# A change to a kernel

A Trainium2 kernel in raw Bass. Each change is traced through the code before it is run; then its result is given, and at the end why.

## The inputs

The reference program's inputs, by name, type and shape:

~~~text
x: float32 [16, 256, 256]
ctx_1024: float32 [16, 256, 256]
mask_BxS2_if1: int32 [16, 256]
L0_attn_w_qkv: float32 [768, 256]
L0_attn_w_proj: float32 [256, 256]
L0_attn_q_norm_w: float32 [16]
L0_attn_k_norm_w: float32 [16]
L0_xattn_Wq: float32 [256, 256]
L0_xattn_Wk: float32 [256, 256]
L0_xattn_Wv: float32 [256, 256]
L0_xattn_Wo: float32 [256, 256]
L0_ffn_routing_token: float32 [256]
L0_ffn_gamma_l: float32 [256]
L0_ffn_w1_l: float32 [128, 256]
L0_ffn_b1_l: float32 [128]
L0_ffn_w2_l: float32 [256, 128]
L0_ffn_b2_l: float32 [256]
L0_ffn_gamma_h: float32 [256]
L0_ffn_w1_h: float32 [1024, 256]
L0_ffn_b1_h: float32 [1024]
L0_ffn_w2_h: float32 [256, 1024]
L0_ffn_b2_h: float32 [256]
~~~

## The kernel

This version passes the check below. Parts that the changes do not touch are left out, as marked.

~~~python
from contextlib import ExitStack
import numpy as np
import concourse.bass as bass
from concourse import mybir
B, T, D, H = 16, 256, 256, 16
HD = D // H
P = 128
TT = T // P
C = D // P
HC = P // HD
TERMS_Q = (0, 0, 0, 1, 1, 2)
TERMS_K = (0, 1, 2, 0, 1, 0)
NPROD = len(TERMS_Q) * HD
ROW_BIAS = NPROD
ROW_MAX = NPROD + 1
K_MAX = ROW_MAX
K_ALL = ROW_MAX + 3
VW = 32
HG = 4
NG = H // HG
FCH = 9
LIGHT = FCH - 1
BIG = -1e30
NORM_EPS, LN_EPS = 1e-6, 1e-5
def build(nc, io):
    f32, bf16, i32 = mybir.dt.float32, mybir.dt.bfloat16, mybir.dt.int32
    ALU, ACT, AX = mybir.AluOpType, mybir.ActivationFunctionType, mybir.AxisListType
    ctx = ExitStack()
    with ctx:
        def sb(name, shape, dt=f32):
            return ctx.enter_context(nc.sbuf_tensor(name, shape, dt))
        def sem(name):
            return ctx.enter_context(nc.semaphore(name))
# ... lines 34 to 45 left out
        xT = sb("xT", [P, C, T]); ctxT = sb("ctxT", [P, C, T]); x1T = sb("x1T", [P, C, T])
        xnT = sb("xnT", [P, C, T])
        x0 = sb("x0", [P, TT, D]); x1c = sb("x1c", [P, TT, D])
# ... lines 49 to 57 left out
        x2b = sb("x2b", [P, TT, D]); rr2 = sb("rr2", [P, TT]); ssm = sb("ssm", [P, TT])
# ... lines 59 to 62 left out
        va = [None] + [sb(f"va{a}", [P, TT, H, VW]) for a in (1, 2)]
        mx = [None] + [sb(f"mx{a}", [P, H, 3]) for a in (1, 2)]
        nm = [None] + [sb(f"nm{a}", [P, TT, H]) for a in (1, 2)]
        nr = [None] + [sb(f"nr{a}", [P, TT, H]) for a in (1, 2)]
        mp = [None] + [sb(f"mp{a}", [P, TT, 3, H], bf16) for a in (1, 2)]
        mT = [None] + [sb(f"mT{a}", [3 * H, T], bf16) for a in (1, 2)]
        pr = sb("pr", [P, 2 * HG, 3 * P])
        oT = [None] + [sb(f"oT{a}", [P, NG, T]) for a in (1, 2)]
        rden = [None] + [sb(f"rden{a}", [P, TT, H]) for a in (1, 2)]
        on = [None] + [sb(f"on{a}", [P, TT, D]) for a in (1, 2)]
        onT = [None] + [sb(f"onT{a}", [P, C, T]) for a in (1, 2)]
        g = sb("g", [P, FCH, T])
        nd = [None] + [[nc.dram_tensor(f"nd{a}{s}", [3, C, P, T], bf16) for s in "qk"] for a in (1, 2)]
        md = [None] + [nc.dram_tensor(f"md{a}", [3, H * T], bf16) for a in (1, 2)]
        kb = nc.dram_tensor("kb", [B, T], bf16)
        bank = [ctx.enter_context(nc.psum_tensor(f"bank{i}", [P, 512], f32)) for i in range(8)]
        bankb = [bk[:, :].bitcast(bf16) for bk in bank]
        FFN_BANK, OT_BANK = 7, 6
        MAX_BANK, TOK_BANK, DIM_BANK, PROJ_BANK = (None, 5, 3), (None, 2, 4), (None, 2, 2), (None, 6, 3)
        SPLIT_BANK = (None, (4, 5), (2, 3))
        def two(name):
            return [None, sem(name + "1"), sem(name + "2")]
        s_weights = sem("weights_loaded"); s_const = sem("consts_ready"); s_setup = sem("setup_step")
        s_kb = sem("keybias_stored"); s_pool = sem("pool_step")
        s_xT = sem("xT_loaded"); s_ctxT = sem("ctxT_loaded"); s_x0 = sem("x0_loaded")
        s_qk1 = sem("qk1_ready"); s_sq = sem("squares_ready"); s_ss = sem("dve_ss"); s_rr = sem("rr_ready"); s_ms = sem("meansq_ready")
        s_qn = sem("qn_ready"); s_rot = sem("pool_rot"); s_rope = sem("rope_ready")
        s_v = two("v_ready"); s_va = two("va_ready")
        s_nat = two("nat_ready"); s_hi = two("hi_ready"); s_rest = two("dve_rest"); s_mid = two("dve_mid")
        s_split = two("split_ready"); s_nd = [None] + [[sem(f"nat_stored{a}{s}") for s in "qk"] for a in (1, 2)]; s_stk = two("stack_loaded")
        s_s = two("scores_ready"); s_mx = two("max_ready"); s_nm = two("dve_nm"); s_mp = two("maxparts_ready")
        s_mt = two("maxT_ready"); s_mT = two("maxT_copied"); s_md = two("max_stored"); s_ml = two("max_loaded")
        s_st = two("scoresT_ready"); s_exp = two("exp_ready"); s_prob = two("probs_ready")
        s_pv = two("out_ready"); s_oT = two("outT_copied"); s_ott = two("outtok_ready")
        s_rd = two("dve_rden"); s_on = two("on_ready"); s_ont = two("onT_ready"); s_onT = two("onT_copied")
        s_o = [None, sem("proj1_ready"), sem("proj2_ready"), sem("ffn_ready")]
        s_y = [None] + [sem(f"dve_y{a}") for a in (1, 2, 3)]
# ... lines 100 to 104 left out
        s_x1t = sem("x1T_ready"); s_x1T = sem("x1T_copied")
        s_ss2 = sem("ss2_ready"); s_sc2 = sem("scale2_ready"); s_ssm = sem("ssm_ready"); s_xn = sem("xn_ready")
        s_xnt = sem("xnT_ready"); s_xnT = sem("xnT_copied"); s_x2b = sem("x2b_ready"); s_x1c = sem("x1c_ready"); s_new = sem("dve_newton")
        s_h = sem("hidden_ready"); s_g = sem("gelu_ready"); s_out = sem("out_stored")
        def wait(eng, s, value):
            if isinstance(value, int) and value <= 0:
                return
            eng.wait_ge(s, value)
        def wait_apart(eng, *waits):
            waits = [(s, v if isinstance(v, int) else eng.to_reg(v)) for s, v in waits]
            eng.wait_ge(s_const, 1)
            for s, value in waits:
                wait(eng, s, value)
        def live(b):
            return not isinstance(b, int) or 0 <= b < B
        def iterations(step, eng):
            for i in range(-1, 4):
                step(i)
            with eng.Fori(4, B - 2) as i:
                step(i)
            for i in range(B - 2, B + 3):
                step(i)
        block = ctx.enter_context(nc.Block())
        @block.sync
        def _(sp):
            def load(dst, src, s):
                sp.dma_start(dst, src).then_inc(s, 16)
# ... lines 132 to 147 left out
            def stacks(a, b):
                for nth, s in enumerate((None, (0, 1), (1, 0))[a]):
                    wait_apart(sp, (s_split[a], 2 * b + nth + 1))
                    wait_apart(sp, (s_stk[a], NSTK[a] * 16 * b))
                    load(nd[a][s].ap().rearrange("p c r t -> r (p c) t"),
                         nat[a][s][:, :, :].rearrange("r p (c t) -> r (p c) t", c=C), s_nd[a][s])
                wait_apart(sp, (s_pv[a], NG * b))
                if a == 2:
                    load(stk[2][1][ROW_BIAS:ROW_BIAS + 1, :, :],
# ... lines 157 to 162 left out
            def maxima(a, b):
                wait_apart(sp, (s_mT[a], b + 1))
                wait_apart(sp, (s_ml[a], 16 * b))
                load(md[a].ap().rearrange("p (h t) -> (p h) t", h=H), mT[a][:, :], s_md[a])
                wait_apart(sp, (s_md[a], 16 * (b + 1)))
                load(stk[a][0][ROW_MAX:ROW_MAX + 3, :, :], md[a].ap().rearrange("p (h t) -> p h t", h=H), s_ml[a])
            def tokens(dram, b):
                return dram[bass.ds(b, 1)].rearrange("o (t p) d -> p (o t) d", p=P)
            def dims(dram, b):
                return dram[bass.ds(b, 1)].rearrange("o (c p) t -> p (o c) t", p=P)
            NSTK = [0, 2 * len(TERMS_Q), 2 * len(TERMS_Q) + 1]
            def step(i):
                if live(i):
                    wait_apart(sp, (s_y[1], i))
                    load(x0[:, :, :], tokens(io["x"], i), s_x0)
                    maxima(1, i)
                if live(i - 1):
                    stacks(2, i - 1)
                if live(i):
                    wait_apart(sp, (s_v[2], i))
                    load(ctxT[:, :, :], dims(io["ctxT"], i), s_ctxT)
                if live(i - 3):
                    wait_apart(sp, (s_x[3], TT * (i - 2)))
                    load(tokens(io["out"], i - 3), xo[3][:, :, :], s_out)
                if live(i - 1):
                    maxima(2, i - 1)
                if live(i + 1):
                    stacks(1, i + 1)
                if live(i + 2):
                    wait_apart(sp, (s_v[1], i + 2))
                    load(xT[:, :, :], dims(io["xT"], i + 2), s_xT)
# ... lines 194 to 201 left out
        def _(pe):
            def mm(out, lhsT, rhs, start, stop, check=False):
                return nc.tensor.matmul(out, lhsT, rhs, start=start, stop=stop, skip_group_check=check)
            def tok_proj(out, src, t, w, lo, n):
                for c in range(C):
                    last = mm(out, src[:, c, t * P:(t + 1) * P], w[:, c, lo:lo + n], c == 0, c == C - 1)
                return last
            def dim_proj(out, w, lo, src):
                for c in range(C):
                    last = mm(out, w[:, c, lo:lo + P], src[:, c, :], c == 0, c == C - 1)
                return last
            def four_transposes(k, src):
                for c in range(C):
                    for t in range(TT):
                        last = nc.tensor.transpose(bank[k][:, c * T + t * P:c * T + (t + 1) * P],
                                                   src[:, t, c * P:(c + 1) * P], idf[:, :])
                return last
            def qk1(b):
                pe.wait_ge(s_xT, 16 * (b + 1))
                for t in range(TT):
                    tok_proj(bank[(1, 4)[t]][:, :], xT, t, wqk1, 0, 2 * D).then_inc(s_qk1, 1)
            def v1(b):
                for t in range(TT):
                    last = tok_proj(bank[0][:, t * D:(t + 1) * D], xT, t, wv1, 0, D)
                last.then_inc(s_v[1], 1)
            def transpose_x1(b):
                pe.wait_ge(s_x[1], TT * (b + 1))
                four_transposes(6, xo[1]).then_inc(s_x1t, 1)
            def qkv2(b):
                pe.wait_ge(s_ctxT, 16 * (b + 1))
                wait(pe, s_y[2], b)
                for c in range(C):
                    last = dim_proj(bank[3][:, c * T:(c + 1) * T], wk2, c * P, ctxT)
                last.then_inc(s_nat[2], 1)
                for t in range(TT):
                    last = tok_proj(bank[0][:, t * D:(t + 1) * D], ctxT, t, wv2, 0, D)
                last.then_inc(s_v[2], 1)
                pe.wait_ge(s_x1T, b + 1)
                for c in range(C):
                    last = dim_proj(bank[2][:, c * T:(c + 1) * T], wq2, c * P, x1T)
                last.then_inc(s_nat[2], 1)
            def transpose_xn(b):
                pe.wait_ge(s_xn, TT * (b + 1))
                four_transposes(5, xn).then_inc(s_xnt, 1)
            def hidden(b, j):
                k = 4 + j % 2
                if j == 0:
                    pe.wait_ge(s_xnT, b + 1)
                    if live(b + 3):
                        pe.wait_ge(s_qn, TT * (b + 4))
                elif j >= 2:
                    pe.wait_ge(s_g, FCH * b + j - 1)
                dim_proj(bank[k][:, 0:T], w1, j * P, xnT).then_inc(s_h, 1)
            def transpose_qk1(b):
                pe.wait_ge(s_rope, TT * (b + 1))
                wait(pe, s_g, FCH * (b - 2))
                for s in range(2):
                    four_transposes(4 + s, qr[:, :, s * D:(s + 1) * D]).then_inc(s_nat[1], 1)
            def scores(a, b, h):
                if h == 0:
                    pe.wait_ge(s_stk[a], 16 * (12 if a == 1 else 13) * (b + 1))
                    pe.wait_ge(s_va[a], b + 1)
                if h == 1 and a == 2 and live(b + 2):
                    pe.wait_ge(s_qn, TT * (b + 2) + 1)
                if h >= 2:
                    pe.wait_ge(s_mx[a], H * b + h - 1)
                k = h % 2
                q, kk = stk[a]
                blocks = bank[k][:, 0:3 * P].rearrange("p (k t) -> p k t", k=3)
                mm(blocks[:, 0:3:2, :], idb[:, :], cmask[:, :, :], True, False, True)
                mm(bank[k][:, 0:P], q[0:K_MAX, h, 0:P], kk[0:K_MAX, h, 0:P], False, False, True)
                mm(bank[k][:, P:3 * P], q[0:K_MAX, h, P:T], kk[0:K_MAX, h, :], False, True, True).then_inc(s_s[a], 1)
            def transpose_max(a, b):
                wait_apart(pe, (s_mp[a], b + 1))
                for t in range(TT):
                    last = nc.tensor.transpose(bankb[MAX_BANK[a]][0:3 * H, t * P:(t + 1) * P], mp[a][:, t, :, :], idb[:, :])
                last.then_inc(s_mt[a], 1)
            def scores_t(a, b, h):
                if h == 0:
                    pe.wait_ge(s_ml[a], 16 * (b + 1))
                    if a == 1:
                        wait(pe, s_rest[2], 2 * b)
                k = 2 + h % 2
                if h >= 2:
                    pe.wait_ge(s_exp[a], H * b + h - 1)
                q, kk = stk[a]
                mm(bank[k][:, 0:T], kk[0:K_ALL, h, 0:P], q[0:K_ALL, h, :], True, True)
                mm(bank[k][:, T:3 * P], kk[0:K_ALL, h, P:T], q[0:K_ALL, h, P:T], True, True).then_inc(s_st[a], 1)
            def values(a, b, gr):
                pe.wait_ge(s_prob[a], H * b + HG * (gr + 1))
                if gr == 0 and a == 2 and live(b + 1):
                    pe.wait_ge(s_y[1], b + 2)
                if gr > 0:
                    pe.wait_ge(s_oT[a], NG * b + gr)
                for key in range(2):
                    for j in range(HG):
                        h = HG * gr + j
                        out = bank[OT_BANK][VW * j:VW * (j + 1), :]
                        if key == 0:
                            mm(out[:, 0:T], va[a][:, 0, h, :], pr[:, h % (2 * HG), 0:T], True, False, True)
                        else:
                            last = mm(out[:, P:T], va[a][:, 1, h, :], pr[:, h % (2 * HG), T:3 * P], False, True, True)
                last.then_inc(s_pv[a], 1)
            def out_tokens(a, b):
                pe.wait_ge(s_oT[a], NG * (b + 1))
                for t in range(TT):
                    for gr in range(NG):
                        last = nc.tensor.transpose(bank[TOK_BANK[a] + t][:, gr * P:(gr + 1) * P],
                                                   oT[a][:, gr, t * P:(t + 1) * P], idf[:, :])
                    last.then_inc(s_ott[a], 1)
            def out_dims(a, b):
                pe.wait_ge(s_on[a], TT * (b + 1))
                four_transposes(DIM_BANK[a], on[a]).then_inc(s_ont[a], 1)
            def out_proj(a, b):
                pe.wait_ge(s_onT[a], b + 1)
                for t in range(TT):
                    last = tok_proj(bank[PROJ_BANK[a]][:, t * D:(t + 1) * D], onT[a], t, (None, wo1, wo2)[a], 0, D)
                last.then_inc(s_o[a], 1)
            def ffn_out(b, t, j):
                if t == 0 and j == 0:
                    wait(pe, s_y[3], b)
                if t == 0:
                    pe.wait_ge(s_g, FCH * b + j + 1)
                last = mm(bank[FFN_BANK][:, t * D:(t + 1) * D], g[:, j, t * P:(t + 1) * P], w2[:, j, :],
                          j == 0, j == FCH - 1)
                if t == TT - 1 and j == FCH - 1:
                    last.then_inc(s_o[3], 1)
            def phase(heads, others):
                for h in range(H + 1):
                    for other in others.get(h, []):
                        other()
                    if heads and h < H:
                        heads(h)
            def step(i):
                s, c, f, l = i, i - 1, i - 2, i - 3
                out2 = {2: [lambda: out_tokens(2, f)], 7: [lambda: out_dims(2, f)],
                        12: [lambda: out_proj(2, f)]} if live(f) else {}
                phase((lambda h: scores(1, s, h)) if live(s) else None, out2)
                if live(s):
                    transpose_max(1, s)
                if live(c):
                    transpose_x1(c)
                    qkv2(c)
                if live(i + 1):
                    qk1(i + 1)
                others = {}
                for j in range(FCH):
                    if live(l):
                        others.setdefault(2 * j if j < 8 else H - 1, []).append(lambda j=j: ffn_out(l, 1, j))
                if live(f):
                    others.setdefault(9, []).append(lambda: transpose_xn(f))
                if live(s):
                    for gr in range(NG):
                        others.setdefault(min(HG * gr + HG + 2, H), []).append(lambda gr=gr: values(1, s, gr))
                phase((lambda h: scores_t(1, s, h)) if live(s) else None, others)
                others = {}
                if live(s):
                    others = {3: [lambda: out_tokens(1, s)], 7: [lambda: out_dims(1, s)],
                              11: [lambda: out_proj(1, s)]}
                if live(f):
                    for j in range(FCH):
                        others.setdefault(1 + 3 * j // 2, []).append(lambda j=j: hidden(f, j))
                phase((lambda h: scores(2, c, h)) if live(c) else None, others)
                if live(c):
                    transpose_max(2, c)
                if live(i + 1):
                    transpose_qk1(i + 1)
                    v1(i + 1)
                others = {}
                if live(f):
                    for j in range(FCH):
                        others.setdefault(0 if j < 5 else 3 * (j - 5) + 1, []).append(lambda j=j: ffn_out(f, 0, j))
                if live(c):
                    for gr in range(NG):
                        others.setdefault(min(HG * gr + HG + 2, H), []).append(lambda gr=gr: values(2, c, gr))
                phase((lambda h: scores_t(2, c, h)) if live(c) else None, others)
            pe.wait_ge(s_weights, 16 * N_WEIGHTS)
            pe.wait_ge(s_const, 1)
            pe.wait_ge(s_setup, N_SETUP)
            iterations(step, pe)
        @block.scalar
        def _(act):
            def copy(out, in_):
                return nc.scalar.activation(out, in_, ACT.Copy)
            def copy_v(a, b):
                act.wait_ge(s_v[a], b + 1)
                wait(act, s_pv[a], NG * b)
                copy(va[a][:, :, :, 0:HD], bank[0][:, :].rearrange("p (t h d) -> p t h d", t=TT, h=H))\
                    .then_inc(s_va[a], 1)
            def copy_dims(dst, k):
                return copy(dst[:, :, :], bank[k][:, :].rearrange("p (c t) -> p c t", c=C))
            def copy_out(a, b):
                act.wait_ge(s_ont[a], b + 1)
                copy_dims(onT[a], DIM_BANK[a]).then_inc(s_onT[a], 1)
            def exponentials(a, b, h):
                act.wait_ge(s_st[a], H * b + h + 1)
                if h >= 2 * HG:
                    act.wait_ge(s_pv[a], NG * b + h // HG - 1)
                else:
                    if a == 1:
                        wait(act, s_pv[2], NG * (b - 1) - 1 + h // HG)
                    elif live(b + 1):
                        act.wait_ge(s_pv[1], NG * (b + 2) - 1 + h // HG)
                    else:
                        act.wait_ge(s_pv[2], NG * b - 1 + h // HG)
                nc.scalar.activation(pr[:, h % (2 * HG), :], bank[2 + h % 2][:, 0:3 * P], ACT.Exp, scale=HD ** -0.5)\
                    .then_inc(s_exp[a], 1)
            def step(i):
                s, c, f = i, i - 1, i - 2
                if live(f):
                    copy_out(2, f)
                if live(c):
                    act.wait_ge(s_x1t, c + 1)
                    wait(act, s_nat[2], 2 * c)
                    copy_dims(x1T, 6).then_inc(s_x1T, 1)
                    high_part(2, c, 1, 0)
                    copy_v(2, c)
                    high_part(2, c, 0, 1)
                if live(f):
                    norms(f)
                if live(i + 1):
                    b = i + 1
                    for t in range(TT):
                        act.wait_ge(s_qk1, TT * b + t + 1)
                        wait(act, s_ss, TT * b)
                        nc.scalar.activation(sq[:, t, :], bank[(1, 4)[t]][:, :], ACT.Square).then_inc(s_sq, 1)
                for h in range(H):
                    if h == 11 and live(f):
                        act.wait_ge(s_xnt, f + 1)
                        wait(act, s_h, FCH * f)
                        copy_dims(xnT, 5).then_inc(s_xnT, 1)
                    if live(s):
                        exponentials(1, s, h)
                for j in range(FCH):
                    if live(f):
                        act.wait_ge(s_h, FCH * f + j + 1)
                        if j == 0:
                            wait(act, s_o[3], f)
                        nc.scalar.activation(g[:, j, :], bank[4 + j % 2][:, 0:T], ACT.Gelu, bias=b1[:, j:j + 1])\
                            .then_inc(s_g, 1)
                    if j == 4 and live(s):
                        copy_out(1, s)
                if live(i + 1):
                    high_part(1, i + 1, 0, 0)
                    high_part(1, i + 1, 1, 1)
                    copy_v(1, i + 1)
                if live(c):
                    for h in range(H):
                        exponentials(2, c, h)
            def norms(b):
                wait(act, s_ssm, b)
                for t in range(TT):
                    act.wait_ge(s_x[2], TT * b + t + 1)
                    nc.scalar.activation(sq2[:, t, :], xo[2][:, t, :], ACT.Square,
                                         accum_out=ss2[:, t:t + 1]).then_inc(s_ss2, 1)
            def high_part(a, b, s, nth):
                act.wait_ge(s_nat[a], 2 * b + nth + 1)
                wait(act, s_nd[a][s], 16 * b)
                copy(nat[a][s][:, 0, :], bank[SPLIT_BANK[a][s]][:, :]).then_inc(s_hi[a], 1)
            act.wait_ge(s_weights, 16 * N_WEIGHTS)
            iterations(step, act)
        @block.vector
        def _(dve):
            V = nc.vector
            def split(a, b, s, nth):
                dve.wait_ge(s_hi[a], 2 * b + nth + 1)
                n = nat[a][s]
                V.tensor_tensor(rest[a][s][:, :], bank[SPLIT_BANK[a][s]][:, :], n[:, 0, :], ALU.subtract)\
                    .then_inc(s_rest[a], 1)
                dve.wait_ge(s_rest[a], 2 * b + nth + 1)
                V.tensor_copy(n[:, 1, :], rest[a][s][:, :]).then_inc(s_mid[a], 1)
                dve.wait_ge(s_mid[a], 2 * b + nth + 1)
                V.tensor_tensor(n[:, 2, :], rest[a][s][:, :], n[:, 1, :], ALU.subtract).then_inc(s_split[a], 1)
            def maxima(a, b, between):
                for h in range(H):
                    if h in between:
                        between[h]()
                    dve.wait_ge(s_s[a], H * b + h + 1)
                    V.tensor_reduce(mx[a][:, h, :], bank[h % 2][:, 0:3 * P].rearrange("p (k t) -> p k t", k=3),
                                    AX.X, ALU.max, negate=True).then_inc(s_mx[a], 1)
                dve.wait_ge(s_mx[a], H * (b + 1))
                V.tensor_copy(nm[a][:, 0, :], mx[a][:, :, 0])
                V.tensor_tensor(nm[a][:, 1, :], mx[a][:, :, 1], mx[a][:, :, 2], ALU.min).then_inc(s_nm[a], 1)
                dve.wait_ge(s_nm[a], 4 * b + 1)
                wait(dve, s_mt[a], b)
                V.tensor_copy(mp[a][:, :, 0, :], nm[a][:, :, :]).then_inc(s_nm[a], 1)
                dve.wait_ge(s_nm[a], 4 * b + 2)
                V.tensor_tensor(nr[a][:, :, :], nm[a][:, :, :], mp[a][:, :, 0, :], ALU.subtract).then_inc(s_nm[a], 1)
                dve.wait_ge(s_nm[a], 4 * b + 3)
                V.tensor_copy(mp[a][:, :, 1, :], nr[a][:, :, :]).then_inc(s_nm[a], 1)
                dve.wait_ge(s_nm[a], 4 * b + 4)
                V.tensor_tensor(mp[a][:, :, 2, :], nr[a][:, :, :], mp[a][:, :, 1, :], ALU.subtract).then_inc(s_mp[a], 1)
            def max_t(a, b):
                dve.wait_ge(s_mt[a], b + 1)
                wait(dve, s_md[a], 16 * b)
                V.tensor_copy(mT[a][:, :], bankb[MAX_BANK[a]][0:3 * H, 0:T]).then_inc(s_mT[a], 1)
            def out_t(a, b, gr):
                dve.wait_ge(s_pv[a], NG * b + gr + 1)
                wait(dve, s_ott[a], TT * b)
                V.tensor_copy(oT[a][:, gr, :], bank[OT_BANK][:, 0:T]).then_inc(s_oT[a], 1)
            def normalise_heads(a, b):
                for t in range(TT):
                    dve.wait_ge(s_ott[a], TT * b + t + 1)
                    o = bank[TOK_BANK[a] + t][:, :].rearrange("p (h w) -> p h w", w=VW)
                    V.reciprocal(rden[a][:, t, :], o[:, :, HD]).then_inc(s_rd[a], 1)
                    dve.wait_ge(s_rd[a], TT * b + t + 1)
                    wait(dve, s_ont[a], b)
                    V.tensor_tensor(on[a][:, t, :].rearrange("p (h d) -> p h d", d=HD), o[:, :, 0:HD],
                                    rden[a][:, t, :].rearrange("p (h o) -> p h o", o=1).to_broadcast([P, H, HD]),
                                    ALU.mult).then_inc(s_on[a], 1)
            def layer_norm(a, b, k, resid):
                dve.wait_ge(s_o[a], b + 1)
                wait(dve, s_x[a], TT * b)
                V.tensor_tensor(y[a][:, :, :], bank[k][:, :].rearrange("p (t d) -> p t d", t=TT), resid[:, :, :], ALU.add)\
                    .then_inc(s_y[a], 1)
                dve.wait_ge(s_y[a], b + 1)
                for t in range(TT):
                    V.bn_stats(st[a][:, t, :], y[a][:, t, :]).then_inc(s_bn[a], 1)
                for t in range(TT):
                    wait_apart(dve, (s_bn[a], TT * b + t + 1))
                    V.bn_aggr(mv[a][:, t, :], st[a][:, t, :]).then_inc(s_mv[a], 1)
                dve.wait_ge(s_mv[a], TT * (b + 1))
                wait(dve, s_rs[a], b)
                V.tensor_scalar(ve[a][:, :], mv[a][:, :, 1], LN_EPS, None, ALU.add).then_inc(s_ve[a], 1)
                dve.wait_ge(s_rs[a], b + 1)
                if a == 1:
                    wait(dve, s_x1t, b)
                    wait(dve, s_x1c, b)
                elif a == 2:
                    wait(dve, s_x2b, b)
                else:
                    wait(dve, s_out, 16 * b)
                for t in range(TT):
                    V.tensor_scalar(xo[a][:, t, :], y[a][:, t, :], mv[a][:, t, 0:1], rstd[a][:, t:t + 1],
                                    ALU.subtract, ALU.mult).then_inc(s_x[a], 1)
            def scale2(b):
                dve.wait_ge(s_ss2, TT * (b + 1))
                wait(dve, s_sc2, b)
                V.tensor_scalar(ssm[:, :], ss2[:, :], 1e-24, None, ALU.max).then_inc(s_ssm, 1)
                dve.wait_ge(s_sc2, b + 1)
                wait(dve, s_xnt, b)
                for t in range(TT):
                    V.tensor_scalar(xn[:, t, :], xo[2][:, t, :], rr2[:, t:t + 1], None, ALU.mult).then_inc(s_xn, 1)
            def scaled_qk(b):
                for t in range(TT):
                    dve.wait_ge(s_sq, TT * b + t + 1)
                    V.tensor_reduce(ss[:, t, :], sq[:, t, :].rearrange("p (h d) -> p h d", d=HD), AX.X, ALU.add)\
                        .then_inc(s_ss, 1)
                dve.wait_ge(s_ss, TT * (b + 1))
                n = NEWTON * b
                V.tensor_scalar(ms[:, :, :], ss[:, :, :], 1.0 / HD, NORM_EPS, ALU.mult, ALU.add).then_inc(s_new, 1)
                dve.wait_ge(s_new, n + 1)
                V.tensor_scalar(nt[:, :, :].bitcast(i32), ms[:, :, :].bitcast(i32), 1, None, ALU.logical_shift_right)\
                    .then_inc(s_new, 1)
                dve.wait_ge(s_new, n + 2)
                V.tensor_scalar(rr[:, :, :].bitcast(i32), nt[:, :, :].bitcast(i32), -1.0, float(0x5F3759DF),
                                ALU.mult, ALU.add).then_inc(s_new, 1)
                for k in range(3):
                    dve.wait_ge(s_new, n + 3 * k + 3)
                    V.tensor_tensor(nt[:, :, :], rr[:, :, :], rr[:, :, :], ALU.mult).then_inc(s_new, 1)
                    dve.wait_ge(s_new, n + 3 * k + 4)
                    V.scalar_tensor_tensor(out=nt[:, :, :], in0=ms[:, :, :], scalar=-0.5, in1=nt[:, :, :],
                                           op0=ALU.mult, op1=ALU.mult).then_inc(s_new, 1)
                    dve.wait_ge(s_new, n + 3 * k + 5)
                    V.scalar_tensor_tensor(out=rr[:, :, :], in0=nt[:, :, :], scalar=1.5, in1=rr[:, :, :],
                                           op0=ALU.add, op1=ALU.mult).then_inc(s_new, 1)
                dve.wait_ge(s_new, n + NEWTON)
                for t in range(TT):
                    wait(dve, s_rope, TT * b)
                    V.tensor_tensor(qn[:, t, :].rearrange("p (h d) -> p h d", d=HD),
                                    bank[(1, 4)[t]][:, :].rearrange("p (h d) -> p h d", d=HD),
                                    rr[:, t, :].rearrange("p (h o) -> p h o", o=1).to_broadcast([P, 2 * H, HD]),
                                    ALU.mult).then_inc(s_qn, 1)
            def step(i):
                s, c, f, l = i, i - 1, i - 2, i - 3
                if live(s):
                    maxima(1, s, {2: lambda: normalise_heads(2, f)} if live(f) else {})
                    max_t(1, s)
                elif live(f):
                    normalise_heads(2, f)
                if live(f):
                    dve.wait_ge(s_x1c, f + 1)
                    layer_norm(2, f, PROJ_BANK[2], x1c)
                if live(c):
                    split(2, c, 1, 0)
                if live(f):
                    scale2(f)
                if live(c):
                    split(2, c, 0, 1)
                if live(i + 1):
                    scaled_qk(i + 1)
                if live(s):
                    for gr in range(NG):
                        out_t(1, s, gr)
                if live(l):
                    dve.wait_ge(s_x2b, l + 1)
                    layer_norm(3, l, FFN_BANK, x2b)
                if live(c):
                    maxima(2, c, {3: lambda: normalise_heads(1, s)} if live(s) else {})
                    max_t(2, c)
                elif live(s):
                    normalise_heads(1, s)
                if live(i + 1):
                    split(1, i + 1, 0, 0)
                    split(1, i + 1, 1, 1)
                if live(s):
                    dve.wait_ge(s_x0, 16 * (s + 1))
                    layer_norm(1, s, PROJ_BANK[1], x0)
                if live(c):
                    for gr in range(NG):
                        out_t(2, c, gr)
            dve.wait_ge(s_kb, 16)
            V.tensor_copy(maskf[:, :], maski[:, :]).then_inc(s_setup, 1)
            dve.wait_ge(s_setup, 1)
            V.tensor_scalar(maskf[:, :], maskf[:, :], 0.0, None, ALU.is_equal).then_inc(s_setup, 1)
            dve.wait_ge(s_setup, 2)
            V.tensor_scalar(maskb[:, :], maskf[:, :], BIG, None, ALU.mult).then_inc(s_setup, 1)
            for a in (1, 2):
                for s in range(2):
                    V.memset(stk[a][s][ROW_BIAS:K_ALL, :, :], 1.0).then_inc(s_setup, 1)
# ... lines 622 to 630 left out
            for t in range(TT):
                for s in range(2):
# ... lines 633 to 635 left out
                    V.scalar_tensor_tensor(out=ropeS[:, t, s, 0:h2], in0=cs[:, t, 1, :], scalar=-1.0,
                                           in1=nw[:, s, h2:HD], op0=ALU.mult, op1=ALU.mult).then_inc(s_setup, 1)
                    V.tensor_tensor(ropeS[:, t, s, h2:HD], cs[:, t, 1, :], nw[:, s, 0:h2], ALU.mult).then_inc(s_setup, 1)
            iterations(step, dve)
        @block.gpsimd
        def _(pool):
            G = nc.gpsimd
            h2 = HD // 2
            def power(out, base, done, ready, b):
                pool.wait_ge(ready, b + 1)
                w = out.shape[-1]
                G.tensor_tensor(out, base, half_[:, 0, 0:w] if len(out.shape) == 2 else half_[:, :, :], ALU.pow)\
                    .then_inc(done, 1)
            def rotate(b):
                for t in range(TT):
                    n = TT * b + t
                    pool.wait_ge(s_qn, n + 1)
                    wait(pool, s_nat[1], 2 * b)
                    four = "p (s h f d) -> p s h f d"
                    qv = qn[:, t, :].rearrange(four, s=2, h=H, f=2)
                    rv = rot[:, t, :].rearrange(four, s=2, h=H, f=2)
                    for s in range(2):
# ... lines 658 to 660 left out
                        for half in range(2):
                            last = G.tensor_tensor(rv[:, s, :, half, :], qv[:, s, :, 1 - half, :],
                                                   ropeS[:, t, s:s + 1, half * h2:(half + 1) * h2]
                                                   .to_broadcast([P, H, h2]), ALU.mult)
                    last.then_inc(s_rot, 1)
                    pool.wait_ge(s_rot, n + 1)
                    G.tensor_tensor(qr[:, t, :], qr[:, t, :], rot[:, t, :], ALU.add).then_inc(s_rope, 1)
            def mask_probs(a, b):
                for h in range(H):
                    wait_apart(pool, (s_exp[a], H * b + h + 1))
                    slot = pr[:, h % (2 * HG), :].rearrange("p (k t) -> p k t", t=P)[:, 0:3:2, :]
                    G.affine_select(out=slot, in_=slot, compare_op=ALU.is_ge, fill=0.0, base=0,
                                    pattern=[[0, 2], [1, P]], channel_multiplier=-1).then_inc(s_prob[a], 1)
            def step(i):
                s, c, f, l = i, i - 1, i - 2, i - 3
                if live(f):
                    power(rstd[2][:, :], ve[2][:, :], s_rs[2], s_ve[2], f)
                    power(rr2[:, :], ssm[:, :], s_sc2, s_ssm, f)
                if live(c):
                    wait_apart(pool, (s_x[1], TT * (c + 1)), (s_y[2], c))
                    G.tensor_copy(x1c[:, :, :], xo[1][:, :, :]).then_inc(s_x1c, 1)
                if live(s):
                    mask_probs(1, s)
                if live(l):
                    power(rstd[3][:, :], ve[3][:, :], s_rs[3], s_ve[3], l)
                if live(i + 1):
                    rotate(i + 1)
                if live(f):
                    pool.wait_ge(s_x[2], TT * (f + 1))
                    wait(pool, s_y[3], f)
                    G.tensor_tensor(x2b[:, :, :], xo[2][:, :, :],
                                    b2sum[:, :].rearrange("p (o d) -> p o d", o=1).to_broadcast([P, TT, D]),
                                    ALU.add).then_inc(s_x2b, 1)
                if live(s):
                    power(rstd[1][:, :], ve[1][:, :], s_rs[1], s_ve[1], s)
                if live(c):
                    mask_probs(2, c)
# ... lines 698 to 702 left out
            for a in (1, 2):
                G.memset(va[a][:, :, :, :], 0.0).then_inc(s_pool, 1)
            pool.wait_ge(s_pool, 5)
            for m in (idf, idb):
                G.affine_select(out=m[:, :], in_=m[:, :], compare_op=ALU.not_equal, fill=1.0, base=0,
                                pattern=[[-1, P]], channel_multiplier=1)
            diag = cmask[:, :, :]
            G.affine_select(out=diag, in_=diag, compare_op=ALU.is_ge, fill=BIG, base=0,
                            pattern=[[0, 2], [-1, P]], channel_multiplier=1)
            for a in (1, 2):
                last = G.memset(va[a][:, :, :, HD:HD + 1], 1.0)
            last.then_inc(s_const, 1)
            pool.wait_ge(s_setup, N_SETUP)
            iterations(step, pool)
NEWTON = 3 + 3 * 3
N_WEIGHTS = 17
N_SETUP = 3 + 5 + 4 + 1 + TT * 2 * 4
def kernel(**inputs):
    import numpy as _np
    import concourse.bacc as _bacc
    from concourse import mybir as _mybir
    from concourse.bass_utils import run_bass_kernel_spmd as _run
    a = {k: _np.asarray(v) for k, v in inputs.items()}
    half = HD // 2
    freqs = _np.float32(32.0) ** (-_np.arange(0, HD, 2, dtype=_np.float32) / _np.float32(HD))
    angle = _np.arange(T, dtype=_np.float32)[:, None] * freqs[None, :].astype(_np.float32)
    arrays = {
        "x": a["x"], "xT": a["x"].transpose(0, 2, 1), "ctxT": a["ctx_1024"].transpose(0, 2, 1),
        "mask": a["mask_BxS2_if1"],
        "wqk1": a["L0_attn_w_qkv"][:2 * D].T, "wv1": a["L0_attn_w_qkv"][2 * D:].T, "wo1": a["L0_attn_w_proj"].T,
        "wq2": a["L0_xattn_Wq"], "wk2": a["L0_xattn_Wk"], "wv2": a["L0_xattn_Wv"], "wo2": a["L0_xattn_Wo"],
        "w1h": a["L0_ffn_w1_h"].T, "w1l": a["L0_ffn_w1_l"].T, "w2h": a["L0_ffn_w2_h"].T, "w2l": a["L0_ffn_w2_l"].T,
        "b1h": a["L0_ffn_b1_h"].reshape(FCH - 1, P).T, "b1l": a["L0_ffn_b1_l"].reshape(1, P).T,
# ... lines 736 to 742 left out
    for name, value in arrays.items():
        value = _np.ascontiguousarray(value)
        feed[f"in_{name}"] = value
        io[name] = nc.dram_tensor(f"in_{name}", value.shape, _mybir.dt.from_np(value.dtype), kind="ExternalInput").ap()
    io["out"] = nc.dram_tensor("out_x", (B, T, D), _mybir.dt.float32, kind="ExternalOutput").ap()
# ... lines 748 to 751 left out
~~~

## The check

Each version is built for the chip and then run in the instruction-level simulator with its race detector on. The run must end, and the outputs must be finite and agree with the reference within bounds. A version can fail by a data race, a semaphore race, a deadlock, NaN or inf, wrong values, a read of memory that it has not written, or a refusal by the build. The simulator fills memory that was never written with NaN and refuses most reads of bytes that still belong to an earlier tile.

## Change 1, to the kernel above

~~~diff
--- before.py
+++ after.py
@@ -78,7 +78,9 @@
         bank = [ctx.enter_context(nc.psum_tensor(f"bank{i}", [P, 512], f32)) for i in range(8)]
         bankb = [bk[:, :].bitcast(bf16) for bk in bank]
         FFN_BANK, OT_BANK = 7, 6
-        MAX_BANK, TOK_BANK, DIM_BANK, PROJ_BANK = (None, 5, 3), (None, 2, 4), (None, 2, 2), (None, 6, 3)
+        MAX_BANK, TOK_BANK, DIM_BANK, PROJ_BANK = (None, 5, 2), (None, 2, 4), (None, 2, 2), (None, 3, 3)
+        V_BANK = (None, 1, 0)
+        S_BANKS, ST_BANKS = (0, 1, 6), (2, 3, 0)
         SPLIT_BANK = (None, (4, 5), (2, 3))
         def two(name):
             return [None, sem(name + "1"), sem(name + "2")]
@@ -222,19 +224,22 @@
                     tok_proj(bank[(1, 4)[t]][:, :], xT, t, wqk1, 0, 2 * D).then_inc(s_qk1, 1)
             def v1(b):
                 for t in range(TT):
-                    last = tok_proj(bank[0][:, t * D:(t + 1) * D], xT, t, wv1, 0, D)
+                    last = tok_proj(bank[V_BANK[1]][:, t * D:(t + 1) * D], xT, t, wv1, 0, D)
                 last.then_inc(s_v[1], 1)
             def transpose_x1(b):
                 pe.wait_ge(s_x[1], TT * (b + 1))
+                if live(b + 1):
+                    pe.wait_ge(s_mx[1], H * (b + 2))
                 four_transposes(6, xo[1]).then_inc(s_x1t, 1)
-            def qkv2(b):
+            def k2(b):
                 pe.wait_ge(s_ctxT, 16 * (b + 1))
                 wait(pe, s_y[2], b)
                 for c in range(C):
                     last = dim_proj(bank[3][:, c * T:(c + 1) * T], wk2, c * P, ctxT)
                 last.then_inc(s_nat[2], 1)
-                for t in range(TT):
-                    last = tok_proj(bank[0][:, t * D:(t + 1) * D], ctxT, t, wv2, 0, D)
+            def vq2(b):
+                for t in range(TT):
+                    last = tok_proj(bank[V_BANK[2]][:, t * D:(t + 1) * D], ctxT, t, wv2, 0, D)
                 last.then_inc(s_v[2], 1)
                 pe.wait_ge(s_x1T, b + 1)
                 for c in range(C):
@@ -260,12 +265,15 @@
             def scores(a, b, h):
                 if h == 0:
                     pe.wait_ge(s_stk[a], 16 * (12 if a == 1 else 13) * (b + 1))
-                    pe.wait_ge(s_va[a], b + 1)
+                if h == 1 and a == 1:
+                    pe.wait_ge(s_va[1], b + 1)
                 if h == 1 and a == 2 and live(b + 2):
                     pe.wait_ge(s_qn, TT * (b + 2) + 1)
-                if h >= 2:
-                    pe.wait_ge(s_mx[a], H * b + h - 1)
-                k = h % 2
+                if h == 2 and live((b - 2, b + 1)[a - 1]):
+                    pe.wait_ge(s_oT[3 - a], NG * (b - 1, b + 2)[a - 1])
+                if h >= 3:
+                    pe.wait_ge(s_mx[a], H * b + h - 2)
+                k = S_BANKS[h % 3]
                 q, kk = stk[a]
                 blocks = bank[k][:, 0:3 * P].rearrange("p (k t) -> p k t", k=3)
                 mm(blocks[:, 0:3:2, :], idb[:, :], cmask[:, :, :], True, False, True)
@@ -281,16 +289,18 @@
                     pe.wait_ge(s_ml[a], 16 * (b + 1))
                     if a == 1:
                         wait(pe, s_rest[2], 2 * b)
-                k = 2 + h % 2
-                if h >= 2:
-                    pe.wait_ge(s_exp[a], H * b + h - 1)
+                if h == 1 and a == 2 and live(b + 1):
+                    pe.wait_ge(s_y[1], b + 2)
+                k = ST_BANKS[h % 3]
+                if h == 2 and a == 1:
+                    wait(pe, s_va[2], b)
+                if h >= 3:
+                    pe.wait_ge(s_exp[a], H * b + h - 2)
                 q, kk = stk[a]
                 mm(bank[k][:, 0:T], kk[0:K_ALL, h, 0:P], q[0:K_ALL, h, :], True, True)
                 mm(bank[k][:, T:3 * P], kk[0:K_ALL, h, P:T], q[0:K_ALL, h, P:T], True, True).then_inc(s_st[a], 1)
             def values(a, b, gr):
                 pe.wait_ge(s_prob[a], H * b + HG * (gr + 1))
-                if gr == 0 and a == 2 and live(b + 1):
-                    pe.wait_ge(s_y[1], b + 2)
                 if gr > 0:
                     pe.wait_ge(s_oT[a], NG * b + gr)
                 for key in range(2):
@@ -337,11 +347,13 @@
                 out2 = {2: [lambda: out_tokens(2, f)], 7: [lambda: out_dims(2, f)],
                         12: [lambda: out_proj(2, f)]} if live(f) else {}
                 phase((lambda h: scores(1, s, h)) if live(s) else None, out2)
+                if live(c):
+                    transpose_x1(c)
+                    k2(c)
                 if live(s):
                     transpose_max(1, s)
                 if live(c):
-                    transpose_x1(c)
-                    qkv2(c)
+                    vq2(c)
                 if live(i + 1):
                     qk1(i + 1)
                 others = {}
@@ -362,15 +374,16 @@
                     for j in range(FCH):
                         others.setdefault(1 + 3 * j // 2, []).append(lambda j=j: hidden(f, j))
                 phase((lambda h: scores(2, c, h)) if live(c) else None, others)
+                if live(i + 1):
+                    transpose_qk1(i + 1)
                 if live(c):
                     transpose_max(2, c)
                 if live(i + 1):
-                    transpose_qk1(i + 1)
                     v1(i + 1)
                 others = {}
                 if live(f):
                     for j in range(FCH):
-                        others.setdefault(0 if j < 5 else 3 * (j - 5) + 1, []).append(lambda j=j: ffn_out(f, 0, j))
+                        others.setdefault(0 if j < FILL_M2 else 3 * (j - FILL_M2) + 1, []).append(lambda j=j: ffn_out(f, 0, j))
                 if live(c):
                     for gr in range(NG):
                         others.setdefault(min(HG * gr + HG + 2, H), []).append(lambda gr=gr: values(2, c, gr))
@@ -386,14 +399,20 @@
             def copy_v(a, b):
                 act.wait_ge(s_v[a], b + 1)
                 wait(act, s_pv[a], NG * b)
-                copy(va[a][:, :, :, 0:HD], bank[0][:, :].rearrange("p (t h d) -> p t h d", t=TT, h=H))\
+                copy(va[a][:, :, :, 0:HD], bank[V_BANK[a]][:, :].rearrange("p (t h d) -> p t h d", t=TT, h=H))\
                     .then_inc(s_va[a], 1)
             def copy_dims(dst, k):
                 return copy(dst[:, :, :], bank[k][:, :].rearrange("p (c t) -> p c t", c=C))
             def copy_out(a, b):
                 act.wait_ge(s_ont[a], b + 1)
                 copy_dims(onT[a], DIM_BANK[a]).then_inc(s_onT[a], 1)
+            def copy_group(a, b, gr):
+                act.wait_ge(s_pv[a], NG * b + gr + 1)
+                wait(act, s_ott[a], TT * b)
+                copy(oT[a][:, gr, :], bank[OT_BANK][:, 0:T]).then_inc(s_oT[a], 1)
             def exponentials(a, b, h):
+                if h % HG == 0 and h >= 2 * HG:
+                    copy_group(a, b, h // HG - 2)
                 act.wait_ge(s_st[a], H * b + h + 1)
                 if h >= 2 * HG:
                     act.wait_ge(s_pv[a], NG * b + h // HG - 1)
@@ -404,8 +423,11 @@
                         act.wait_ge(s_pv[1], NG * (b + 2) - 1 + h // HG)
                     else:
                         act.wait_ge(s_pv[2], NG * b - 1 + h // HG)
-                nc.scalar.activation(pr[:, h % (2 * HG), :], bank[2 + h % 2][:, 0:3 * P], ACT.Exp, scale=HD ** -0.5)\
+                nc.scalar.activation(pr[:, h % (2 * HG), :], bank[ST_BANKS[h % 3]][:, 0:3 * P], ACT.Exp, scale=HD ** -0.5)\
                     .then_inc(s_exp[a], 1)
+                if h == H - 1:
+                    copy_group(a, b, NG - 2)
+                    copy_group(a, b, NG - 1)
             def step(i):
                 s, c, f = i, i - 1, i - 2
                 if live(f):
@@ -477,7 +499,7 @@
                     if h in between:
                         between[h]()
                     dve.wait_ge(s_s[a], H * b + h + 1)
-                    V.tensor_reduce(mx[a][:, h, :], bank[h % 2][:, 0:3 * P].rearrange("p (k t) -> p k t", k=3),
+                    V.tensor_reduce(mx[a][:, h, :], bank[S_BANKS[h % 3]][:, 0:3 * P].rearrange("p (k t) -> p k t", k=3),
                                     AX.X, ALU.max, negate=True).then_inc(s_mx[a], 1)
                 dve.wait_ge(s_mx[a], H * (b + 1))
                 V.tensor_copy(nm[a][:, 0, :], mx[a][:, :, 0])
@@ -495,10 +517,6 @@
                 dve.wait_ge(s_mt[a], b + 1)
                 wait(dve, s_md[a], 16 * b)
                 V.tensor_copy(mT[a][:, :], bankb[MAX_BANK[a]][0:3 * H, 0:T]).then_inc(s_mT[a], 1)
-            def out_t(a, b, gr):
-                dve.wait_ge(s_pv[a], NG * b + gr + 1)
-                wait(dve, s_ott[a], TT * b)
-                V.tensor_copy(oT[a][:, gr, :], bank[OT_BANK][:, 0:T]).then_inc(s_oT[a], 1)
             def normalise_heads(a, b):
                 for t in range(TT):
                     dve.wait_ge(s_ott[a], TT * b + t + 1)
@@ -509,11 +527,12 @@
                     V.tensor_tensor(on[a][:, t, :].rearrange("p (h d) -> p h d", d=HD), o[:, :, 0:HD],
                                     rden[a][:, t, :].rearrange("p (h o) -> p h o", o=1).to_broadcast([P, H, HD]),
                                     ALU.mult).then_inc(s_on[a], 1)
-            def layer_norm(a, b, k, resid):
+            def add_residual(a, b, k, resid):
                 dve.wait_ge(s_o[a], b + 1)
                 wait(dve, s_x[a], TT * b)
                 V.tensor_tensor(y[a][:, :, :], bank[k][:, :].rearrange("p (t d) -> p t d", t=TT), resid[:, :, :], ALU.add)\
                     .then_inc(s_y[a], 1)
+            def layer_norm(a, b):
                 dve.wait_ge(s_y[a], b + 1)
                 for t in range(TT):
                     V.bn_stats(st[a][:, t, :], y[a][:, t, :]).then_inc(s_bn[a], 1)
@@ -576,12 +595,15 @@
                 s, c, f, l = i, i - 1, i - 2, i - 3
                 if live(s):
                     maxima(1, s, {2: lambda: normalise_heads(2, f)} if live(f) else {})
-                    max_t(1, s)
                 elif live(f):
                     normalise_heads(2, f)
                 if live(f):
                     dve.wait_ge(s_x1c, f + 1)
-                    layer_norm(2, f, PROJ_BANK[2], x1c)
+                    add_residual(2, f, PROJ_BANK[2], x1c)
+                if live(s):
+                    max_t(1, s)
+                if live(f):
+                    layer_norm(2, f)
                 if live(c):
                     split(2, c, 1, 0)
                 if live(f):
@@ -590,26 +612,25 @@
                     split(2, c, 0, 1)
                 if live(i + 1):
                     scaled_qk(i + 1)
-                if live(s):
-                    for gr in range(NG):
-                        out_t(1, s, gr)
                 if live(l):
                     dve.wait_ge(s_x2b, l + 1)
-                    layer_norm(3, l, FFN_BANK, x2b)
+                    add_residual(3, l, FFN_BANK, x2b)
+                    layer_norm(3, l)
                 if live(c):
                     maxima(2, c, {3: lambda: normalise_heads(1, s)} if live(s) else {})
-                    max_t(2, c)
                 elif live(s):
                     normalise_heads(1, s)
+                if live(s):
+                    dve.wait_ge(s_x0, 16 * (s + 1))
+                    add_residual(1, s, PROJ_BANK[1], x0)
                 if live(i + 1):
                     split(1, i + 1, 0, 0)
+                if live(c):
+                    max_t(2, c)
+                if live(i + 1):
                     split(1, i + 1, 1, 1)
                 if live(s):
-                    dve.wait_ge(s_x0, 16 * (s + 1))
-                    layer_norm(1, s, PROJ_BANK[1], x0)
-                if live(c):
-                    for gr in range(NG):
-                        out_t(2, c, gr)
+                    layer_norm(1, s)
             dve.wait_ge(s_kb, 16)
             V.tensor_copy(maskf[:, :], maski[:, :]).then_inc(s_setup, 1)
             dve.wait_ge(s_setup, 1)
@@ -714,6 +735,7 @@
             last.then_inc(s_const, 1)
             pool.wait_ge(s_setup, N_SETUP)
             iterations(step, pool)
+FILL_M2 = 5
 NEWTON = 3 + 3 * 3
 N_WEIGHTS = 17
 N_SETUP = 3 + 5 + 4 + 1 + TT * 2 * 4
~~~

### Trace

1. Hunks in order.
 - Bank table: MAX 2 moves bank 3→2, PROJ 1 moves 6→3, v1 moves 0→1. Scores rotate over 0, 1, 6 and transposed scores over 2, 3, 0.
 - `v1`, `transpose_x1`, `k2`/`vq2`: `qkv2` is split, and bank 6 gains a wait on `s_mx[1]`.
 - `scores`: the `s_va` wait moves, an `s_oT` wait is new at h=2, and mx distance becomes 3.
 - `scores_t`: new waits `s_y[1]` at h=1 and `s_va[2]` at h=2; exp distance becomes 3. `values` loses its `s_y[1]` wait.
 - PE `step`: x1 and k2 go before `transpose_max(1)`; `transpose_qk1` goes before `transpose_max(2)`; `FILL_M2`=5.
 - ACT: `copy_v` bank, `copy_group` (oT, bank 6), exp bank.
 - DVE: `S_BANKS`, `out_t` removed, `layer_norm` split into `add_residual` and the rest, step order altered.

2. Names and operands. `V_BANK`, `S_BANKS`, `ST_BANKS` are set in `build` before the engine blocks; `FILL_M2` is a module name set before `build` is called and keeps the old value 5. `copy_group` reads fp32 PSUM and writes SBUF on ScalarE, a legal pair. Scores use 384 of 512 columns. No SBUF tensor grows.

3. Rotation distance. At h=3 bank 0 is reused; `s_mx[a] >= H*b+1` means the read of h=0 is done. h=15 waits for 13, which covers h=12. For `scores_t`, h=14 waits for exp 12, covering h=11. Both distances match three banks. The tails (h=13 bank 1 or 3, h=14 bank 6 or 0, h=15 bank 0 or 2) need other waits, taken next.

4. Bank 0. Does `scores(1,s,0)` overwrite `scores_t(2,s-2,14)`? `values(2,·,3)` at phase index 16 waited for `s_prob[2]` 16, and each mask waited for its exp. After scores(1,s,15), `transpose_max(1,s)` waits `s_mp`, which follows all maxima, then v2 writes bank 0. Next `scores_t(1,s,2)` waits `s_va[2] >= s`, meaning batches through c are copied. `scores(2,c,0)` follows `values(1,s,3)`, and `scores_t(2,c,2)` follows `transpose_max(2,c)`.

5. The same bank at i=16: s=16 is dead, c=15, and the `s_va[2]` wait is gone from `scores(2,15,0)`. Is copy_v(2,15) ordered before it? ACT runs `copy_v(2, c)` and then `high_part(2, c, 0, 1)`; the second hi increment leads to `split(2,c,0,1)`, `stacks` waits `s_split[2]` 2b+2, and scores waits `s_stk[2]` 208*16. ScalarE is strict FIFO by the Trainium skill's TensorE page, and the increment sits on the later engine instruction. That chain covers both bank 0 and va[2].

6. Bank 1. qk1(i+1) follows `transpose_max(1,s)`, so h=13 has been read. `scores(2,c,1)` waits `s_qn` TT*(c+2)+1, which is t=0 of batch i+1. Does v1(i+1) overwrite scores(2,c,13)? Head 15 only proves 13 reductions, but `transpose_max(2, c)` is still ahead of `v1(i + 1)` and waits `s_mp[2]`. At i=-1 and 0, where c is dead, `s_rope` in `transpose_qk1` proves the qn reads. The next step's scores(1,·,1) waits `s_va[1] >= b+1`.

7. Bank 6. `scores(1,b,2)` waits `s_oT[2] >= NG*(b-1)`: for b=2 that is 4, batch 0 in full; b=5 gives 16, batches 0..3. For b=0, 1 there was no such batch. `transpose_x1(c)` waits `s_mx[1] >= H*(c+2)`, all of batch s. At i=16 this wait vanishes; the previous content is values(2,14), and `out_tokens(2,14)` in the first phase waits `s_oT[2]` 60, so copy_group(2,14,3) is finished.
 `vq2` waits `s_x1T` before values(1,s,0) writes bank 6. At s=0 `transpose_max(1,0)` covers it. `scores(2,c,2)` waits `s_oT[1] >= NG*(c+2)`, batch s; at i=16 the x1T wait has already covered bank 6. values(2,c,0) follows `s_mp[2]`.

8. Banks 2 and 3. out_dims(2,f) on bank 2 follows the values wait; its ACT read ends before out_proj(2,f), by `s_onT[2]`. out_proj then writes bank 3, and k2(c) waits `s_y[2] >= c`, batch f added. At c=0 that wait is empty, but bank 3 holds out_proj(1,0); `transpose_x1(0)` first waits `s_x[1] >= 2`, which follows y[1]. `scores_t(1,s,0)` waits `s_rest[2] >= 2s`, both k and q subtracted.
 out_tokens(1,s) on 2 and 3 is consumed by `s_on[1]`, and out_dims by `s_onT[1]`. Then transpose_max(2,c) takes bank 2, whose read is ordered by `s_ml[2]` before scores_t(2,c,0). The bank 3 projection is covered by `s_y[1] >= c+2` at `scores_t(2,c,1)`. With s dead at i=16, bank 3 holds k2, already covered through `s_stk[2]`. Removing that wait from `values` matches the move off bank 6.

9. Banks 4 and 5. `transpose_max(1,s)` on bank 5 follows out_dims(2,f), which waited for `s_on[2]`. For f dead, bank 5 held batch s's k, proven split by `s_stk[1]`. transpose_xn follows `s_ml[1]`, or `s_xn` alone once s is dead. `transpose_qk1(i+1)` waits `s_g >= FCH*(i-1)`, every gelu of f. At i=16, out_tokens(2,14) overwrites hidden(13) banks: copy_group increments come later on ACT than those gelus, so `s_oT[2]` covers them.

10. Can ACT and PE block each other over copy_group? ACT before exp 8 waits `s_pv` +1; PE emits group 0 at index 6, needing prob 4 only, and heads up to 5 need exp 3. Group 1 at index 10 needs prob 8 and oT 1, both earlier than exp 8 or at it. Group 2 at index 14 needs prob 12 and oT 2, where oT 2 stands before exp 12. Group 3 at 16 needs prob 16 and oT 3; after exp 15 ACT issues copy 2 (pv 3, ready), then copy 3. PE head 15 needs exp 13. No cycle. The `s_ott` wait is TT*b, the previous batch, issued one step before or in the first phase; it also guards oT against overwrite.
 The xnT copy at ACT h=11 needs PE index 9, which needs `s_xn` from DVE before its LN3.

11. DVE order. k2(c) precedes transpose_max(1,s) and needs y[2] of f; DVE issues `add_residual(2, f...)` before `max_t(1, s)`, so the new PE order agrees. That residual needs out_proj(2,f), index 12, and x1c(f), made by Pool a step earlier. LN2 then needs Pool's rstd, at the head of Pool's step. LN3 needs ffn_out(l,1) in phase two, with no need of scores(2).
 After maxima(2,c): residual 1 needs out_proj index 11; split(1,·,0) needs transpose_qk1, then max_t(2) needs transpose_max(2), the PE order. Pool's rotate(i+1) stands ahead of its power(rstd1), so `s_rope` does not depend on LN1. SP runs maxima(2,c) before stacks(1,i+1); the second split comes after max_t(2), as SP wants.

12. Loop form. In `Fori(4, 14)` every new `live` is true for the integers too: b-2 ≥ 2, b+1 ≤ 14. Counts are expressions in i, with one incrementing engine per semaphore: s_oT is now raised by ACT only. `ctxT` reload waits `s_v[2]`, later than k2 in PE order. Omitted parts of SP `stacks` and Pool `rotate` do not carry the changed banks in any printed line.

13. Weighing. No read before write, unordered reuse or cycle was found. The riskiest access is `scores(2,15,0)` on bank 0 without its va wait, closed by `high_part(2, c, 0, 1)` after `copy_v(2, c)` and the `s_stk[2]` wait. Next is bank 1 under v1, closed by `transpose_max(2, c)`. The remaining doubt is how the detector follows such indirect chains. The forecast is that the version will pass.

Verdict before the run: it passes the check (chance of passing: 86 in 100).

### Result

The version passed the check.

## Why change 1 passed

A near version failed with a data race:

~~~text
PsumBankConflict: PSUM bank conflict (core 0): DVE READ(bank6) and the earlier PE WRITE(bank6) both use PSUM bank 6, partitions 0-31, and nothing orders them: the earlier instruction is PE instruction #214 and engine DVE is only synchronized with PE instructions through #207.
Prior Instruction I-1005 :  PE Matmult out=[dt.float32@bank6_set+384:[[512, 128], [1, 128]]] in=[dt.float32@idf_set:[[128, 128], [1, 128]], dt.float32@x1_set+384:[[512, 128], [1, 128]]] start_tensor_calc=True stop_tensor_calc=True is_transpose=True tile_size=(128, 128) tile_position=(0, 0)  update:S[x1T_ready]++1
[cut]
~~~

From that version to this one (the hunks that bear on the fault; 3 others are left out):

~~~diff
--- before.py
+++ after.py
@@ -229,4 +229,6 @@
             def transpose_x1(b):
                 pe.wait_ge(s_x[1], TT * (b + 1))
+                if live(b + 1):
+                    pe.wait_ge(s_mx[1], H * (b + 2))
                 four_transposes(6, xo[1]).then_inc(s_x1t, 1)
             def k2(b):
~~~

The easiest place to break is bank 6, now shared by scores, the x1 transposes and the values groups. Heads 2, 5, 8, 11 and 14 of `scores` land there through `S_BANKS[h % 3]`. `scores(1,s,15)` waits only for `s_mx[1]` at H*s + 13, so heads 0 to 12 are reduced and the bank 6 read of head 14 may be pending. `transpose_x1(c)` now runs before `transpose_max(1, s)`, so the `s_mp[1]` wait no longer stands in front of it. `pe.wait_ge(s_mx[1], H * (b + 2))` with b = c closes this: all 16 heads of batch s are reduced first.

The near version lacks that line. Its message names a DVE READ of bank 6 and the PE transpose from `x1_set+384` into `bank6_set+384`, with nothing ordering them; the read is likely head 14's `tensor_reduce`. The rule, from the message and the Trainium skill's PSUM page, is that two engines on one bank and quadrant must be ordered, whatever the columns.

The old kernel kept scores in banks 0 and 1, so bank 6 held none. The new wait adds no cycle, since `maxima(1, s)` needs only PE work issued before the transposes. When s is dead, `s_oT[2]` in `out_tokens(2, f)` covers the bank at i = 16.

On a chip. No chip run of this version is shown, and a pass in the simulator leaves that open.

The trace in hindsight. The forecast was right. Step 7 decided it: it found the `s_mx[1]` wait over all of batch s, the line whose absence made the near version race. Step 13 ranks bank 0 at `scores(2,15,0)` as the riskiest access, while the run evidence points to bank 6. The pass settles its doubt about indirect chains in the detector for this build. Step 11 rests in part on `stacks` and `rotate`, which are partly left out.

To carry over. When a rotation of PSUM banks takes in a bank that another producer also writes, and that producer is moved ahead of an instruction whose wait covered the last reads, count which tail reads the remaining waits prove and check that an explicit wait covers the rest.
